# A change to a kernel

A Trainium2 kernel in Tile for eight cores. Each change is traced through the code before it is run; then its result is given, and at the end why.

## The inputs

From the reference program:

~~~python
kernel_name = 'mk_adj_preln_d4_adj_r2_d5c449'
~~~

The reference program's inputs, by name, type and shape, before any split over the cores:

~~~text
x: bfloat16 [8192, 64]
adj: bfloat16 [8192, 8192]
L0_gnn_u: bfloat16 [8192, 64]
L1_gnn_W: bfloat16 [64, 128]
L2_gnn_t: bfloat16 [1]
L3_gnn_W0: bfloat16 [64, 64]
L3_gnn_b0: bfloat16 [64]
L3_gnn_W1: bfloat16 [64, 64]
L3_gnn_b1: bfloat16 [64]
L3_gnn_W2: bfloat16 [64, 64]
L3_gnn_b2: bfloat16 [64]
~~~

## The kernel

This version passes the check below.

~~~python
import concourse.bass as bass
import concourse.tile as tile
from concourse import mybir
from concourse.masks import make_identity
ALU = mybir.AluOpType
ACT = mybir.ActivationFunctionType
AX = mybir.AxisListType
F32 = mybir.dt.float32
BF16 = mybir.dt.bfloat16
GROUPS = [list(range(8))]
D = 64
NT = 8
PAIRS = [(0, 2), (2, 2), (4, 2), (6, 2)]
FINE = [(0, 2), (2, 2), (4, 2), (6, 1), (7, 1)]
def input_shard_spec():
    row = ("core_a", "core_b", "hbm")
    return {"adj": (row, None), "x": (row, None), "L0_gnn_u": (row, None)}
def kernel(tc, ins, outs):
    nc = tc.nc
    adj, x, u, out = ins["adj"], ins["x"], ins["L0_gnn_u"], outs[0]
    E = mybir.EngineType
    with (
        tc.sbuf_pool(name="const", bufs=1) as cpool,
        tc.sbuf_pool(name="adjt", bufs=1) as apool,
        tc.sbuf_pool(name="hall", bufs=2) as hpool,
        tc.sbuf_pool(name="work", bufs=1) as wpool,
        tc.psum_pool(name="acc", bufs=6) as accp,
        tc.psum_pool(name="misc", bufs=2) as miscp,
        tc.sbuf_pool(name="stage", bufs=6) as spool,
        tc.manual_schedule(engines={E.PE, E.DVE, E.Activation, E.Pool, E.SP}),
    ):
        xb = wpool.tile([128, 8, D], BF16, name="xb")
        ub = wpool.tile([128, 8, D], BF16, name="ub")
        nc.sync.dma_start(out=xb[:].rearrange("p s f -> p (s f)"), in_=x.rearrange("(p s) f -> p (s f)", s=8))
        nc.sync.dma_start(out=ub[:].rearrange("p s f -> p (s f)"), in_=u.rearrange("(p s) f -> p (s f)", s=8))
        adjv = adj.rearrange("(g b s) (r q c) -> s q g b r c", g=4, b=32, s=8, r=8, q=4)
        at = [apool.tile([128, 8192], BF16, name=f"at_{t}") for t in range(8)]
        def load(t, g):
            st = spool.tile([128, 8, 256], BF16, name="st")
            for q in range(4):
                nc.sync.dma_start(out=st[32 * q : 32 * q + 32], in_=adjv[t, q, g])
            return st
        def transpose_in(t, g, st):
            src = st[:].bitcast(F32).rearrange("p r (a cb) -> p r cb a", cb=4)
            dst = at[t][:].bitcast(F32).rearrange("p (r cb g b) -> p r cb g b", r=8, cb=4, g=4)
            nc.vector.transpose(out=dst[:, :, :, g, :], in_=src)
        eps = cpool.tile([128, 1], F32, name="eps")
        nc.vector.memset(eps[:], 1e-5)
        warm = cpool.tile([128, 1], F32, name="warm")
        nc.scalar.activation(out=warm[:], in_=eps[:], func=ACT.Abs_reciprocal_sqrt, bias=eps[:])
        id32 = cpool.tile([128, 128], F32, name="id32")
        make_identity(nc, id32[:])
        wl1 = cpool.tile([64, 128], BF16, name="wl1")
        w0b = cpool.tile([64, 64], BF16, name="w0b")
        w1b = cpool.tile([64, 64], BF16, name="w1b")
        w2b = cpool.tile([64, 64], BF16, name="w2b")
        bb = cpool.tile([64, 3], BF16, name="bb")
        nc.gpsimd.dma_start(out=wl1[:], in_=ins["L1_gnn_W"][:, :])
        nc.gpsimd.dma_start(out=w0b[:], in_=ins["L3_gnn_W0"][:, :])
        nc.gpsimd.dma_start(out=w1b[:], in_=ins["L3_gnn_W1"][:, :])
        nc.gpsimd.dma_start(out=w2b[:], in_=ins["L3_gnn_W2"][:, :])
        for k in range(3):
            nc.gpsimd.dma_start(out=bb[:, k : k + 1], in_=ins[f"L3_gnn_b{k}"].rearrange("(p o) -> p o", o=1))
        h0m = wpool.tile([128, 8, D + 1], BF16, name="h0m")
        nc.gpsimd.memset(h0m[:, :, D : D + 1], 1.0)
        keep = wpool.tile([128, 8, D], F32, name="keep")
        nc.gpsimd.tensor_scalar(
            out=keep[:], in0=ub[:], scalar1=0.1, scalar2=1.0 / 0.9, op0=ALU.is_ge, op1=ALU.mult
        )
        def bc(ap, n):
            return ap.unsqueeze(2).to_broadcast([128, n, D])
        def center(src, xc, n):
            mean = wpool.tile([128, n], F32, name=f"mean{n}", bufs=4 if n == 2 else 2)
            nc.vector.tensor_reduce(out=mean[:], in_=src, axis=AX.X, op=ALU.add)
            nc.vector.scalar_tensor_tensor(
                out=xc, in0=bc(mean[:], n), scalar=-1.0 / D, in1=src, op0=ALU.mult, op1=ALU.add
            )
        def variance(xc, var, n):
            for k in range(n):
                junk = wpool.tile([128, D], F32, name="junk", bufs=2)
                nc.scalar.activation(
                    out=junk[:], in_=xc[:, k, :], func=ACT.Square, scale=0.125, accum_out=var[:, k : k + 1]
                )
        def rsqrt(var):
            nc.scalar.activation(out=var, in_=var, func=ACT.Abs_reciprocal_sqrt, bias=eps[:])
        class Exchange:
            def __init__(self, pieces, f=D):
                self.pieces, self.f = pieces, f
                self.tiles = []
                for i, (s0, n) in enumerate(pieces):
                    if n == 8:
                        self.tiles.append(hpool.tile([128, 8, n * f], BF16, name="hbig", bufs=1))
                    elif i < 3:
                        self.tiles.append(hpool.tile([128, 8, n * f], BF16, name=f"hq{i}"))
                    elif i == 3:
                        last = hpool.tile([128, 2 * 8 * f], BF16, name="hq3")
                        if n == 2:
                            self.tiles.append(last[:].rearrange("p (r f) -> p r f", r=8))
                        else:
                            for h in range(2):
                                self.tiles.append(
                                    last[:, h * 8 * f : (h + 1) * 8 * f].rearrange("p (r f) -> p r f", r=8)
                                )
                self.cm = tc.collective(
                    replica_groups=GROUPS, shared_outs=[t[:] for t in self.tiles], sems=len(pieces)
                )
                self.cc = self.cm.__enter__()
                self.where = {s0 + k: (i, k) for i, (s0, n) in enumerate(pieces) for k in range(n)}
            def send(self, i, src):
                inc = self.cc.remote_dma_broadcast_einops(
                    self.tiles[i][:], src, remote_sem=self.cc.sems[i], repeat="R p f -> S p R f"
                )
                self.cc.wait_inc(self.cc.sems[i], inc, acquire=[self.tiles[i][:]])
                if i == len(self.pieces) - 1:
                    self.cm.__exit__(None, None, None)
            def rhs(self, r, s):
                i, k = self.where[s]
                return self.tiles[i][:, r, k * self.f : (k + 1) * self.f]
        def lhs(t, r, s):
            v = at[t][:].rearrange("p (r cb m two) -> p r cb m two", r=8, cb=4, two=2)
            return v[:, r, s // 2, :, s % 2]
        class Acc:
            def __init__(self, groups, ex):
                self.ex, self.f, self.groups, self.where = ex, ex.f, groups, {}
                self.tiles = [None] * len(groups)
                for i, (t0, n) in enumerate(groups):
                    for k in range(n):
                        self.where[t0 + k] = (i, k)
                self.left = [n * 64 for _, n in groups]
            def mm(self, t, r, s):
                i, k = self.where[t]
                first = self.tiles[i] is None
                if first:
                    self.tiles[i] = accp.tile([128, self.groups[i][1], self.f], F32, name="acc")
                self.left[i] -= 1
                nc.tensor.matmul(
                    self.tiles[i][:, k, :], lhsT=lhs(t, r, s), rhs=self.ex.rhs(r, s),
                    start=first, stop=self.left[i] == 0, skip_group_check=True,
                )
            def items(self, ts, ss):
                return [(self, t, r, s) for t in ts for r in range(8) for s in ss]
            def block(self, ts, ss):
                run(self.items(ts, ss))
        def run(items):
            for a, t, r, s in items:
                a.mm(t, r, s)
        class Project:
            def __init__(self, xc, w, cols, n):
                self.xc, self.w, self.cols, self.n = xc, w, cols, n
            def transpose(self):
                self.hps = miscp.tile([128, 512], F32, name="mps")
                for k in range(self.n):
                    nc.tensor.transpose(self.hps[0:64, k * 128 : (k + 1) * 128], self.xc[:, k, :], id32[:])
                self.hT = wpool.tile([64, 256], F32, name="hT", bufs=2)
                w = self.n * 128
                nc.scalar.activation(out=self.hT[:, 0:w], in_=self.hps[0:64, 0:w], func=ACT.Relu)
            def matmul(self):
                self.ops = miscp.tile([128, 512], F32, name="mps")
                c = self.cols
                for k in range(self.n):
                    nc.tensor.matmul(
                        self.ops[:, k * c : (k + 1) * c], lhsT=self.hT[:, k * 128 : (k + 1) * 128],
                        rhs=self.w, start=True, stop=True,
                    )
            def scaled(self, dst, rstd, c0):
                for k in range(self.n):
                    o = k * self.cols + c0
                    nc.scalar.activation(
                        out=dst[:, k, :], in_=self.ops[:, o : o + D], func=ACT.Identity, scale=rstd[:, k : k + 1]
                    )
        stages = {}
        xc0 = wpool.tile([128, 8, D], F32, name="xc0")
        sq0 = wpool.tile([128, 8, D], F32, name="sq0")
        v0 = wpool.tile([128, 8], F32, name="v0")
        center(xb[:], xc0[:], 8)
        nc.vector.scalar_tensor_tensor(
            out=sq0[:], in0=xc0[:], scalar=1.0 / D, in1=xc0[:], op0=ALU.mult, op1=ALU.mult
        )
        nc.vector.tensor_reduce(out=v0[:], in_=sq0[:], axis=AX.X, op=ALU.add)
        rsqrt(v0[:])
        nc.vector.scalar_tensor_tensor(
            out=sq0[:], in0=xc0[:], scalar=0.0, in1=keep[:], op0=ALU.max, op1=ALU.mult
        )
        nc.vector.tensor_tensor(out=h0m[:, :, 0:D], in0=sq0[:], in1=bc(v0[:], 8), op=ALU.mult)
        ex0 = Exchange([(0, 8)], D + 1)
        ex0.send(0, h0m[:].rearrange("p s f -> p (s f)"))
        ex1 = Exchange(FINE)
        wl1f = cpool.tile([64, 128], F32, name="wl1f")
        w0f = cpool.tile([64, 64], F32, name="w0f")
        w1f = cpool.tile([64, 64], F32, name="w1f")
        w2f = cpool.tile([64, 64], F32, name="w2f")
        for dst, src in ((wl1f, wl1), (w0f, w0b), (w1f, w1b), (w2f, w2b)):
            nc.scalar.copy(out=dst[:], in_=src[:])
        bbc = cpool.tile([64, 3, 128], F32, name="bbc")
        nc.scalar.copy(out=bbc[:], in_=bb[:].unsqueeze(2).to_broadcast([64, 3, 128]))
        w2t = cpool.tile([64, 64], F32, name="w2t")
        wab = cpool.tile([64, 128], F32, name="wab")
        t1 = cpool.tile([64, 64], F32, name="t1")
        wg = cpool.tile([64, 64], F32, name="wg")
        cb = cpool.tile([128, 3, D], F32, name="cb")
        def weights():
            wps = miscp.tile([128, 512], F32, name="mps")
            nc.tensor.transpose(wps[0:64, 0:64], w2f[:], id32[0:64, 0:64])
            nc.tensor.transpose(wps[0:64, 64:128], wl1f[:, 0:64], id32[0:64, 0:64])
            nc.tensor.transpose(wps[0:64, 128:192], wl1f[:, 64:128], id32[0:64, 0:64])
            nc.scalar.copy(out=w2t[:], in_=wps[0:64, 0:64])
            nc.scalar.copy(out=wab[:], in_=wps[0:64, 64:192])
            wps2 = miscp.tile([128, 512], F32, name="mps")
            nc.tensor.matmul(wps2[0:64, 0:64], lhsT=w1f[:], rhs=w2t[:], start=True, stop=True)
            nc.scalar.copy(out=t1[:], in_=wps2[0:64, 0:64])
            wps3 = miscp.tile([128, 512], F32, name="mps")
            nc.tensor.matmul(wps3[0:64, 0:64], lhsT=w0f[:], rhs=t1[:], start=True, stop=True)
            nc.scalar.copy(out=wg[:], in_=wps3[0:64, 0:64])
            wps4 = miscp.tile([128, 512], F32, name="mps")
            nc.tensor.matmul(wps4[:, 0:64], lhsT=bbc[:, 0, :], rhs=t1[:], start=True, stop=True)
            nc.tensor.matmul(wps4[:, 64:128], lhsT=bbc[:, 1, :], rhs=w2t[:], start=True, stop=True)
            nc.tensor.matmul(wps4[:, 128:192], lhsT=bbc[:, 2, :], rhs=id32[0:64, 0:64], start=True, stop=True)
            nc.scalar.copy(out=cb[:].rearrange("p k f -> p (k f)"), in_=wps4[:, 0:192])
            nc.gpsimd.tensor_scalar(out=cb[:, 2, :], in0=cb[:, 2, :], scalar1=1.0, scalar2=None, op0=ALU.add)
        xf = wpool.tile([128, 8, D], F32, name="xf")
        rdeg = wpool.tile([128, 8], F32, name="rdeg")
        self1 = wpool.tile([128, 8, D], F32, name="self1")
        acc0 = Acc(FINE, ex0)
        acc1 = Acc(PAIRS, ex1)
        post = {}
        def l0_center(i):
            s0, n = FINE[i]
            a = acc0.tiles[i]
            sl = slice(s0, s0 + n)
            nc.vector.tensor_tensor(out=xf[:, sl, :], in0=xb[:, sl, :], in1=a[:, :, 0:D], op=ALU.add)
            xc = wpool.tile([128, n, D], F32, name=f"xc{n}", bufs=4 if n == 2 else 2)
            center(xf[:, sl, :], xc[:], n)
            var = wpool.tile([128, n], F32, name=f"var{n}", bufs=4)
            variance(xc, var, n)
            nc.vector.tensor_scalar(
                out=rdeg[:, sl].unsqueeze(2), in0=a[:, :, D : D + 1], scalar1=1.0, scalar2=None, op0=ALU.max
            )
            nc.vector.reciprocal(out=rdeg[:, sl], in_=rdeg[:, sl])
            post[i] = (Project(xc, wab[:], 2 * D, n), var)
        def l0_transpose(i):
            p, var = post[i]
            p.transpose()
            rsqrt(var[:])
        def l0_send(i):
            p, var = post[i]
            s0, n = FINE[i]
            p.matmul()
            g1 = wpool.tile([128, n, D], BF16, name=f"g{n}", bufs=4 if n == 2 else 2)
            p.scaled(g1, var, D)
            ex1.send(i, g1[:].rearrange("p s f -> p (s f)"))
            p.scaled(self1[:, s0 : s0 + n, :], var, 0)
        def tile_in(t, mid=None, at_g=3):
            sts = [load(t, g) for g in range(4)]
            for g in range(4):
                if mid is not None and g == at_g:
                    l0_center(mid)
                transpose_in(t, g, sts[g])
            if mid is not None:
                l0_transpose(mid)
                l0_send(mid)
            acc0.block([t], range(8))
        J0, J1, J2 = (0, 1), (2, 3), (4, 5)
        weights()
        tile_in(0)
        tile_in(1)
        tile_in(2, 0)
        tile_in(3)
        acc1.block([0, 1], J0)
        tile_in(4, 1)
        acc1.block([2, 3, 4], J0)
        tile_in(5)
        acc1.block([0, 1, 2, 3], J1)
        acc1.block([5], J0)
        acc1.block([4, 5], J1)
        tile_in(6, 2)
        acc1.block([6], J0)
        acc1.block([6], J1)
        acc1.block([0, 1, 2], J2)
        tile_in(7, 3, 2)
        fill = acc1.items([3], J2) + acc1.items(range(4), (6,)) + acc1.items([7], J0)
        l0_center(4)
        run(fill[:32])
        l0_transpose(4)
        run(fill[32:48])
        l0_send(4)
        run(fill[48:])
        acc1.block(range(4), (7,))
        acc1.block([4, 5], (4, 5, 6, 7))
        acc1.block([6], (4, 5, 6, 7))
        acc1.block([7], range(2, 8))
        ex2 = Exchange(PAIRS)
        h2f = wpool.tile([128, 8, D], F32, name="h2f")
        def interleave(chains):
            for _, _, f in sorted((t, i, f) for i, c in enumerate(chains) for t, f in c):
                f()
        def l1_post(i):
            s0, n = PAIRS[i]
            sl = slice(s0, s0 + n)
            tmp = wpool.tile([128, n, D], F32, name="hx", bufs=4)
            xc = wpool.tile([128, n, D], F32, name="xc2", bufs=4)
            var = wpool.tile([128, n], F32, name="var2", bufs=4)
            mean = wpool.tile([128, n], F32, name="mean2", bufs=4)
            h2b = wpool.tile([128, n, D], BF16, name="g2", bufs=4)
            v = nc.vector
            def finish():
                v.scalar_tensor_tensor(
                    out=h2b[:], in0=xc[:], scalar=0.0, in1=bc(var[:], n), op0=ALU.max, op1=ALU.mult
                )
                ex2.send(i, h2b[:].rearrange("p s f -> p (s f)"))
            def spread():
                variance(xc, var, n)
                rsqrt(var[:])
            steps = [
                (0.0, lambda: v.tensor_tensor(out=tmp[:], in0=acc1.tiles[i][:], in1=bc(rdeg[:, sl], n), op=ALU.mult)),
                (0.33, lambda: v.tensor_tensor(out=tmp[:], in0=tmp[:], in1=self1[:, sl, :], op=ALU.add)),
                (0.66, lambda: v.scalar_tensor_tensor(
                    out=xf[:, sl, :], in0=tmp[:], scalar=0.0, in1=xf[:, sl, :], op0=ALU.max, op1=ALU.add)),
                (0.99, lambda: v.tensor_reduce(out=mean[:], in_=xf[:, sl, :], axis=AX.X, op=ALU.add)),
                (1.32, lambda: v.scalar_tensor_tensor(
                    out=xc[:], in0=bc(mean[:], n), scalar=-1.0 / D, in1=xf[:, sl, :], op0=ALU.mult, op1=ALU.add)),
                (1.33, spread),
                (2.5, finish),
                (3.7, lambda: v.scalar_tensor_tensor(
                    out=h2f[:, sl, :], in0=xc[:], scalar=0.0, in1=bc(var[:], n), op0=ALU.max, op1=ALU.mult)),
                (3.9, lambda: v.scalar_tensor_tensor(
                    out=xf[:, sl, :], in0=h2f[:, sl, :], scalar=-0.1, in1=xf[:, sl, :], op0=ALU.mult, op1=ALU.add)),
            ]
            return [(t + 0.9 * i, f) for t, f in steps]
        interleave([l1_post(i) for i in range(4)])
        ex3 = Exchange(PAIRS)
        acc2 = Acc(PAIRS, ex2)
        def l2_center(i):
            s0, n = PAIRS[i]
            sl = slice(s0, s0 + n)
            xc = wpool.tile([128, n, D], F32, name="xc2", bufs=4)
            var = wpool.tile([128, n], F32, name="var2", bufs=4)
            post[i] = (Project(xc, wg[:], D, n), var)
            mean = wpool.tile([128, n], F32, name="mean2", bufs=4)
            v = nc.vector
            return [
                (0.5 * i, lambda: v.tensor_reduce(out=mean[:], in_=xf[:, sl, :], axis=AX.X, op=ALU.add)),
                (0.5 * i + 0.33, lambda: v.scalar_tensor_tensor(
                    out=xc[:], in0=bc(mean[:], n), scalar=-1.0 / D, in1=xf[:, sl, :], op0=ALU.mult, op1=ALU.add)),
                (0.5 * i + 0.34, lambda: variance(xc, var, n)),
            ]
        def l2_send(i):
            p, var = post[i]
            n = p.n
            p.matmul()
            g3 = wpool.tile([128, n, D], BF16, name=f"g{n}", bufs=4 if n == 2 else 2)
            p.scaled(g3, var, 0)
            ex3.send(i, g3[:].rearrange("p s f -> p (s f)"))
        interleave([l2_center(i) for i in range(4)])
        acc2.block(range(8), (0, 1))
        def square(t):
            for hf in range(2):
                a = at[t][:, hf * 4096 : (hf + 1) * 4096]
                if t in (0, 3, 6):
                    nc.scalar.activation(out=a, in_=a, func=ACT.Square)
                else:
                    nc.vector.tensor_tensor(out=a, in0=a, in1=a, op=ALU.mult)
        def l2_post(i):
            s0, n = PAIRS[i]
            sl = slice(s0, s0 + n)
            pr = wpool.tile([128, n, D], F32, name="hx", bufs=4)
            nc.vector.scalar_tensor_tensor(
                out=pr[:], in0=acc2.tiles[i][:], scalar=-0.01, in1=h2f[:, sl, :], op0=ALU.mult, op1=ALU.mult
            )
            dot = wpool.tile([128, n], F32, name="dot", bufs=2)
            nc.vector.tensor_reduce(out=dot[:], in_=pr[:], axis=AX.X, op=ALU.add)
            nc.vector.tensor_tensor(out=xf[:, sl, :], in0=xf[:, sl, :], in1=bc(dot[:], n), op=ALU.add)
            nc.vector.tensor_tensor(
                out=xf[:, sl, :], in0=xf[:, sl, :], in1=cb[:, 2, :].unsqueeze(1).to_broadcast([128, n, D]), op=ALU.add
            )
        acc2.block([0], range(2, 8))
        fill = acc2.items(range(1, 8), range(2, 8))
        l0_transpose(0)
        run(fill[:16])
        l0_transpose(1)
        run(fill[16:24])
        l2_send(0)
        run(fill[24:32])
        l2_send(1)
        run(fill[32:40])
        l0_transpose(2)
        run(fill[40:56])
        l0_transpose(3)
        run(fill[56:64])
        l2_send(2)
        run(fill[64:72])
        l2_send(3)
        run(fill[72:])
        for t, i in ((0, None), (1, None), (2, 0), (3, None), (4, 1), (5, 2), (6, 3), (7, None)):
            square(t)
            if i is not None:
                l2_post(i)
        def bias_send(acc, l, nxt, i):
            s0, n = PAIRS[i]
            z = wpool.tile([128, n, D], BF16, name=f"g{n}", bufs=4 if n == 2 else 2)
            nc.vector.tensor_tensor(
                out=z[:], in0=acc.tiles[i][:], in1=cb[:, l, :].unsqueeze(1).to_broadcast([128, n, D]), op=ALU.add
            )
            nxt.send(i, z[:].rearrange("p s f -> p (s f)"))
        acc3a = Acc(PAIRS, ex3)
        exa = Exchange(PAIRS)
        for i in range(4):
            for t in ((1, 0), (2, 3), (4, 5), (7, 6))[i]:
                acc3a.block([t], range(8))
            bias_send(acc3a, 0, exa, i)
        acc3b = Acc(PAIRS, exa)
        exb = Exchange(PAIRS)
        acc3b.block(range(8), (0, 1))
        acc3b.block(range(8), (2, 3))
        for i in range(4):
            acc3b.block([2 * i], range(4, 8))
            acc3b.block([2 * i + 1], range(4, 8))
            bias_send(acc3b, 1, exb, i)
        acc3c = Acc(FINE, exb)
        exc = Exchange(FINE)
        outv = out.rearrange("(r p s) f -> p r s f", r=8, s=8)
        acc3c.block(range(8), (0, 1))
        for i, (s0, n) in enumerate(FINE):
            for t in range(s0, s0 + n):
                acc3c.block([t], range(2, 8))
            y = wpool.tile([128, n, D], BF16, name=f"g{n}", bufs=4 if n == 2 else 2)
            nc.vector.tensor_tensor(out=y[:], in0=acc3c.tiles[i][:], in1=xf[:, s0 : s0 + n, :], op=ALU.add)
            exc.send(i, y[:].rearrange("p s f -> p (s f)"))
            nc.sync.dma_start(
                out=outv[:, :, s0 : s0 + n, :],
                in_=exc.tiles[i].rearrange("p r (s f) -> p r s f", s=n),
            )
~~~

## The check

Each version is built for the chip and then run in the instruction-level simulator with its race detector on. The run must end, and the outputs must be finite and agree with the reference within bounds. A version can fail by a data race, a semaphore race, a deadlock, NaN or inf, wrong values, a read of memory that it has not written, or a refusal by the build. The simulator fills memory that was never written with NaN and refuses most reads of bytes that still belong to an earlier tile. Tile gives a tile its slot at its first write; tiles of one tag take their slots in the order in which the code first writes them, while other ready work may be reordered; a deadlock over slots is found when the kernel is built.

## Change 1, to the kernel above

~~~diff
--- before.py
+++ after.py
@@ -11,7 +11,9 @@
 D = 64
 NT = 8
 PAIRS = [(0, 2), (2, 2), (4, 2), (6, 2)]
-FINE = [(0, 2), (2, 2), (4, 2), (6, 1), (7, 1)]
+SINGLES = [(t, 1) for t in range(8)]
+HEAD = [(0, 1), (1, 1), (2, 2), (4, 2), (6, 2)]
+TAIL = [(0, 4), (4, 2), (6, 1), (7, 1)]
 def input_shard_spec():
     row = ("core_a", "core_b", "hbm")
     return {"adj": (row, None), "x": (row, None), "L0_gnn_u": (row, None)}
@@ -24,9 +26,9 @@
         tc.sbuf_pool(name="adjt", bufs=1) as apool,
         tc.sbuf_pool(name="hall", bufs=2) as hpool,
         tc.sbuf_pool(name="work", bufs=1) as wpool,
-        tc.psum_pool(name="acc", bufs=6) as accp,
-        tc.psum_pool(name="misc", bufs=2) as miscp,
-        tc.sbuf_pool(name="stage", bufs=6) as spool,
+        tc.psum_pool(name="acc", bufs=5) as accp,
+        tc.psum_pool(name="misc", bufs=3) as miscp,
+        tc.sbuf_pool(name="stage", bufs=7) as spool,
         tc.manual_schedule(engines={E.PE, E.DVE, E.Activation, E.Pool, E.SP}),
     ):
         xb = wpool.tile([128, 8, D], BF16, name="xb")
@@ -63,14 +65,14 @@
             nc.gpsimd.dma_start(out=bb[:, k : k + 1], in_=ins[f"L3_gnn_b{k}"].rearrange("(p o) -> p o", o=1))
         h0m = wpool.tile([128, 8, D + 1], BF16, name="h0m")
         nc.gpsimd.memset(h0m[:, :, D : D + 1], 1.0)
-        keep = wpool.tile([128, 8, D], F32, name="keep")
+        keep = wpool.tile([128, 8, D], F32, name="h2f")
         nc.gpsimd.tensor_scalar(
             out=keep[:], in0=ub[:], scalar1=0.1, scalar2=1.0 / 0.9, op0=ALU.is_ge, op1=ALU.mult
         )
         def bc(ap, n):
             return ap.unsqueeze(2).to_broadcast([128, n, D])
         def center(src, xc, n):
-            mean = wpool.tile([128, n], F32, name=f"mean{n}", bufs=4 if n == 2 else 2)
+            mean = wpool.tile([128, n], F32, name=f"mean{n}", bufs=4 if n < 8 else 1)
             nc.vector.tensor_reduce(out=mean[:], in_=src, axis=AX.X, op=ALU.add)
             nc.vector.scalar_tensor_tensor(
                 out=xc, in0=bc(mean[:], n), scalar=-1.0 / D, in1=src, op0=ALU.mult, op1=ALU.add
@@ -87,30 +89,28 @@
             def __init__(self, pieces, f=D):
                 self.pieces, self.f = pieces, f
                 self.tiles = []
-                for i, (s0, n) in enumerate(pieces):
-                    if n == 8:
-                        self.tiles.append(hpool.tile([128, 8, n * f], BF16, name="hbig", bufs=1))
-                    elif i < 3:
-                        self.tiles.append(hpool.tile([128, 8, n * f], BF16, name=f"hq{i}"))
-                    elif i == 3:
-                        last = hpool.tile([128, 2 * 8 * f], BF16, name="hq3")
-                        if n == 2:
-                            self.tiles.append(last[:].rearrange("p (r f) -> p r f", r=8))
-                        else:
-                            for h in range(2):
-                                self.tiles.append(
-                                    last[:, h * 8 * f : (h + 1) * 8 * f].rearrange("p (r f) -> p r f", r=8)
-                                )
+                whole = any(n > 2 for _, n in pieces)
+                if whole:
+                    big = hpool.tile([128, 8, 8 * f], BF16, name=f"hbig", bufs=1, padded_shape=[128, 8, 8 * (D + 1)])
+                    self.big = big
+                for s0, n in pieces:
+                    if whole:
+                        self.tiles.append(big[:, :, s0 * f : (s0 + n) * f])
+                        continue
+                    if n == 2 or s0 % 2 == 0:
+                        last = hpool.tile([128, 2 * 8 * f], BF16, name=f"hq{s0 // 2}")
+                    o = (s0 % 2) * 8 * f
+                    self.tiles.append(last[:, o : o + n * 8 * f].rearrange("p (r f) -> p r f", r=8))
                 self.cm = tc.collective(
-                    replica_groups=GROUPS, shared_outs=[t[:] for t in self.tiles], sems=len(pieces)
+                    replica_groups=GROUPS, shared_outs=list(self.tiles), sems=len(pieces)
                 )
                 self.cc = self.cm.__enter__()
                 self.where = {s0 + k: (i, k) for i, (s0, n) in enumerate(pieces) for k in range(n)}
             def send(self, i, src):
                 inc = self.cc.remote_dma_broadcast_einops(
-                    self.tiles[i][:], src, remote_sem=self.cc.sems[i], repeat="R p f -> S p R f"
+                    self.tiles[i], src, remote_sem=self.cc.sems[i], repeat="R p f -> S p R f"
                 )
-                self.cc.wait_inc(self.cc.sems[i], inc, acquire=[self.tiles[i][:]])
+                self.cc.wait_inc(self.cc.sems[i], inc, acquire=[self.tiles[i]])
                 if i == len(self.pieces) - 1:
                     self.cm.__exit__(None, None, None)
             def rhs(self, r, s):
@@ -120,7 +120,8 @@
             v = at[t][:].rearrange("p (r cb m two) -> p r cb m two", r=8, cb=4, two=2)
             return v[:, r, s // 2, :, s % 2]
         class Acc:
-            def __init__(self, groups, ex):
+            def __init__(self, groups, ex, pool=accp):
+                self.pool = pool
                 self.ex, self.f, self.groups, self.where = ex, ex.f, groups, {}
                 self.tiles = [None] * len(groups)
                 for i, (t0, n) in enumerate(groups):
@@ -131,7 +132,12 @@
                 i, k = self.where[t]
                 first = self.tiles[i] is None
                 if first:
-                    self.tiles[i] = accp.tile([128, self.groups[i][1], self.f], F32, name="acc")
+                    n = self.groups[i][1]
+                    if self.pool is miscp:
+                        bank = miscp.tile([128, 512], F32, name="mps")
+                    else:
+                        bank = accp.tile([128, 512], F32, name="acc")
+                    self.tiles[i] = bank[:, 0 : n * self.f].rearrange("p (k f) -> p k f", k=n)
                 self.left[i] -= 1
                 nc.tensor.matmul(
                     self.tiles[i][:, k, :], lhsT=lhs(t, r, s), rhs=self.ex.rhs(r, s),
@@ -169,8 +175,8 @@
                         out=dst[:, k, :], in_=self.ops[:, o : o + D], func=ACT.Identity, scale=rstd[:, k : k + 1]
                     )
         stages = {}
-        xc0 = wpool.tile([128, 8, D], F32, name="xc0")
-        sq0 = wpool.tile([128, 8, D], F32, name="sq0")
+        xc0 = wpool.tile([128, 8, D], F32, name="self1")
+        sq0 = wpool.tile([128, 8, D], F32, name="xf")
         v0 = wpool.tile([128, 8], F32, name="v0")
         center(xb[:], xc0[:], 8)
         nc.vector.scalar_tensor_tensor(
@@ -184,7 +190,7 @@
         nc.vector.tensor_tensor(out=h0m[:, :, 0:D], in0=sq0[:], in1=bc(v0[:], 8), op=ALU.mult)
         ex0 = Exchange([(0, 8)], D + 1)
         ex0.send(0, h0m[:].rearrange("p s f -> p (s f)"))
-        ex1 = Exchange(FINE)
+        ex1 = Exchange(SINGLES)
         wl1f = cpool.tile([64, 128], F32, name="wl1f")
         w0f = cpool.tile([64, 64], F32, name="w0f")
         w1f = cpool.tile([64, 64], F32, name="w1f")
@@ -220,15 +226,15 @@
         xf = wpool.tile([128, 8, D], F32, name="xf")
         rdeg = wpool.tile([128, 8], F32, name="rdeg")
         self1 = wpool.tile([128, 8, D], F32, name="self1")
-        acc0 = Acc(FINE, ex0)
-        acc1 = Acc(PAIRS, ex1)
+        acc0 = Acc(SINGLES, ex0, miscp)
+        acc1 = Acc(HEAD, ex1)
         post = {}
         def l0_center(i):
-            s0, n = FINE[i]
+            s0, n = SINGLES[i]
             a = acc0.tiles[i]
             sl = slice(s0, s0 + n)
             nc.vector.tensor_tensor(out=xf[:, sl, :], in0=xb[:, sl, :], in1=a[:, :, 0:D], op=ALU.add)
-            xc = wpool.tile([128, n, D], F32, name=f"xc{n}", bufs=4 if n == 2 else 2)
+            xc = wpool.tile([128, n, D], F32, name=f"xc{n}", bufs=4)
             center(xf[:, sl, :], xc[:], n)
             var = wpool.tile([128, n], F32, name=f"var{n}", bufs=4)
             variance(xc, var, n)
@@ -243,65 +249,58 @@
             rsqrt(var[:])
         def l0_send(i):
             p, var = post[i]
-            s0, n = FINE[i]
+            s0, n = SINGLES[i]
             p.matmul()
-            g1 = wpool.tile([128, n, D], BF16, name=f"g{n}", bufs=4 if n == 2 else 2)
+            g1 = wpool.tile([128, n, D], BF16, name=f"g{n}", bufs=4)
             p.scaled(g1, var, D)
             ex1.send(i, g1[:].rearrange("p s f -> p (s f)"))
             p.scaled(self1[:, s0 : s0 + n, :], var, 0)
-        def tile_in(t, mid=None, at_g=3):
+        weights()
+        for t in range(8):
             sts = [load(t, g) for g in range(4)]
             for g in range(4):
-                if mid is not None and g == at_g:
-                    l0_center(mid)
+                if t > 0 and g == 2:
+                    l0_center(t - 1)
                 transpose_in(t, g, sts[g])
-            if mid is not None:
-                l0_transpose(mid)
-                l0_send(mid)
+            if t > 0:
+                l0_transpose(t - 1)
+                l0_send(t - 1)
             acc0.block([t], range(8))
-        J0, J1, J2 = (0, 1), (2, 3), (4, 5)
-        weights()
-        tile_in(0)
-        tile_in(1)
-        tile_in(2, 0)
-        tile_in(3)
-        acc1.block([0, 1], J0)
-        tile_in(4, 1)
-        acc1.block([2, 3, 4], J0)
-        tile_in(5)
-        acc1.block([0, 1, 2, 3], J1)
-        acc1.block([5], J0)
-        acc1.block([4, 5], J1)
-        tile_in(6, 2)
-        acc1.block([6], J0)
-        acc1.block([6], J1)
-        acc1.block([0, 1, 2], J2)
-        tile_in(7, 3, 2)
-        fill = acc1.items([3], J2) + acc1.items(range(4), (6,)) + acc1.items([7], J0)
-        l0_center(4)
-        run(fill[:32])
-        l0_transpose(4)
-        run(fill[32:48])
-        l0_send(4)
-        run(fill[48:])
-        acc1.block(range(4), (7,))
-        acc1.block([4, 5], (4, 5, 6, 7))
-        acc1.block([6], (4, 5, 6, 7))
-        acc1.block([7], range(2, 8))
-        ex2 = Exchange(PAIRS)
+            if 1 <= t <= 6:
+                fill = acc1.items([t], range(t - 1)) + acc1.items(range(t + 1), [t - 1])
+                keep_back = 32 if t == 6 else 0
+                run(fill[: len(fill) - keep_back])
+                held = fill[len(fill) - keep_back :]
+        fill = held + acc1.items(range(6), [6])
+        l0_center(7)
+        run(fill[:36])
+        l0_transpose(7)
+        run(fill[36:52])
+        l0_send(7)
+        run(fill[52:])
+        acc1.block([0, 1, 2, 3, 4, 5], [7])
+        acc1.block([6], [6, 7])
+        acc1.block([7], range(8))
+        ex2 = Exchange(HEAD)
         h2f = wpool.tile([128, 8, D], F32, name="h2f")
         def interleave(chains):
             for _, _, f in sorted((t, i, f) for i, c in enumerate(chains) for t, f in c):
                 f()
         def l1_post(i):
-            s0, n = PAIRS[i]
+            s0, n = HEAD[i]
             sl = slice(s0, s0 + n)
-            tmp = wpool.tile([128, n, D], F32, name="hx", bufs=4)
-            xc = wpool.tile([128, n, D], F32, name="xc2", bufs=4)
-            var = wpool.tile([128, n], F32, name="var2", bufs=4)
-            mean = wpool.tile([128, n], F32, name="mean2", bufs=4)
-            h2b = wpool.tile([128, n, D], BF16, name="g2", bufs=4)
+            tmp = wpool.tile([128, n, D], F32, name=f"hx{n}", bufs=4)
+            xc = wpool.tile([128, n, D], F32, name=f"xc{n}", bufs=4)
+            var = wpool.tile([128, n], F32, name=f"var{n}", bufs=4)
+            mean = wpool.tile([128, n], F32, name=f"mean{n}", bufs=4 if n < 8 else 1)
+            h2b = wpool.tile([128, n, D], BF16, name=f"g{n}", bufs=4)
             v = nc.vector
+            def weigh():
+                for k in range(n):
+                    v.scalar_tensor_tensor(
+                        out=tmp[:, k, :], in0=acc1.tiles[i][:, k, :], scalar=rdeg[:, s0 + k : s0 + k + 1],
+                        in1=self1[:, s0 + k, :], op0=ALU.mult, op1=ALU.add,
+                    )
             def finish():
                 v.scalar_tensor_tensor(
                     out=h2b[:], in0=xc[:], scalar=0.0, in1=bc(var[:], n), op0=ALU.max, op1=ALU.mult
@@ -311,22 +310,21 @@
                 variance(xc, var, n)
                 rsqrt(var[:])
             steps = [
-                (0.0, lambda: v.tensor_tensor(out=tmp[:], in0=acc1.tiles[i][:], in1=bc(rdeg[:, sl], n), op=ALU.mult)),
-                (0.33, lambda: v.tensor_tensor(out=tmp[:], in0=tmp[:], in1=self1[:, sl, :], op=ALU.add)),
-                (0.66, lambda: v.scalar_tensor_tensor(
+                (0.0, weigh),
+                (0.36, lambda: v.scalar_tensor_tensor(
                     out=xf[:, sl, :], in0=tmp[:], scalar=0.0, in1=xf[:, sl, :], op0=ALU.max, op1=ALU.add)),
-                (0.99, lambda: v.tensor_reduce(out=mean[:], in_=xf[:, sl, :], axis=AX.X, op=ALU.add)),
-                (1.32, lambda: v.scalar_tensor_tensor(
+                (0.69, lambda: v.tensor_reduce(out=mean[:], in_=xf[:, sl, :], axis=AX.X, op=ALU.add)),
+                (1.02, lambda: v.scalar_tensor_tensor(
                     out=xc[:], in0=bc(mean[:], n), scalar=-1.0 / D, in1=xf[:, sl, :], op0=ALU.mult, op1=ALU.add)),
-                (1.33, spread),
-                (2.5, finish),
-                (3.7, lambda: v.scalar_tensor_tensor(
+                (1.03, spread),
+                (2.2 if n == 2 else 1.9, finish),
+                (4.0, lambda: v.scalar_tensor_tensor(
                     out=h2f[:, sl, :], in0=xc[:], scalar=0.0, in1=bc(var[:], n), op0=ALU.max, op1=ALU.mult)),
-                (3.9, lambda: v.scalar_tensor_tensor(
+                (4.2, lambda: v.scalar_tensor_tensor(
                     out=xf[:, sl, :], in0=h2f[:, sl, :], scalar=-0.1, in1=xf[:, sl, :], op0=ALU.mult, op1=ALU.add)),
             ]
-            return [(t + 0.9 * i, f) for t, f in steps]
-        interleave([l1_post(i) for i in range(4)])
+            return [(t + (0.27 * i if i < 2 else 0.9 * i - 0.9), f) for t, f in steps]
+        interleave([l1_post(i) for i in range(5)])
         ex3 = Exchange(PAIRS)
         acc2 = Acc(PAIRS, ex2)
         def l2_center(i):
@@ -347,7 +345,7 @@
             p, var = post[i]
             n = p.n
             p.matmul()
-            g3 = wpool.tile([128, n, D], BF16, name=f"g{n}", bufs=4 if n == 2 else 2)
+            g3 = wpool.tile([128, n, D], BF16, name=f"g{n}", bufs=4)
             p.scaled(g3, var, 0)
             ex3.send(i, g3[:].rearrange("p s f -> p (s f)"))
         interleave([l2_center(i) for i in range(4)])
@@ -362,9 +360,9 @@
         def l2_post(i):
             s0, n = PAIRS[i]
             sl = slice(s0, s0 + n)
-            pr = wpool.tile([128, n, D], F32, name="hx", bufs=4)
+            pr = wpool.tile([128, n, D], F32, name="hx2", bufs=4)
             nc.vector.scalar_tensor_tensor(
-                out=pr[:], in0=acc2.tiles[i][:], scalar=-0.01, in1=h2f[:, sl, :], op0=ALU.mult, op1=ALU.mult
+                out=pr[:], in0=acc2.tiles[i], scalar=-0.01, in1=h2f[:, sl, :], op0=ALU.mult, op1=ALU.mult
             )
             dot = wpool.tile([128, n], F32, name="dot", bufs=2)
             nc.vector.tensor_reduce(out=dot[:], in_=pr[:], axis=AX.X, op=ALU.add)
@@ -396,9 +394,9 @@
                 l2_post(i)
         def bias_send(acc, l, nxt, i):
             s0, n = PAIRS[i]
-            z = wpool.tile([128, n, D], BF16, name=f"g{n}", bufs=4 if n == 2 else 2)
+            z = wpool.tile([128, n, D], BF16, name=f"g{n}", bufs=4)
             nc.vector.tensor_tensor(
-                out=z[:], in0=acc.tiles[i][:], in1=cb[:, l, :].unsqueeze(1).to_broadcast([128, n, D]), op=ALU.add
+                out=z[:], in0=acc.tiles[i], in1=cb[:, l, :].unsqueeze(1).to_broadcast([128, n, D]), op=ALU.add
             )
             nxt.send(i, z[:].rearrange("p s f -> p (s f)"))
         acc3a = Acc(PAIRS, ex3)
@@ -415,15 +413,15 @@
             acc3b.block([2 * i], range(4, 8))
             acc3b.block([2 * i + 1], range(4, 8))
             bias_send(acc3b, 1, exb, i)
-        acc3c = Acc(FINE, exb)
-        exc = Exchange(FINE)
+        acc3c = Acc(TAIL, exb)
+        exc = Exchange(TAIL)
         outv = out.rearrange("(r p s) f -> p r s f", r=8, s=8)
         acc3c.block(range(8), (0, 1))
-        for i, (s0, n) in enumerate(FINE):
+        for i, (s0, n) in enumerate(TAIL):
             for t in range(s0, s0 + n):
                 acc3c.block([t], range(2, 8))
-            y = wpool.tile([128, n, D], BF16, name=f"g{n}", bufs=4 if n == 2 else 2)
-            nc.vector.tensor_tensor(out=y[:], in0=acc3c.tiles[i][:], in1=xf[:, s0 : s0 + n, :], op=ALU.add)
+            y = wpool.tile([128, n, D], BF16, name=f"g{n}", bufs=4 if n <= 2 else 1)
+            nc.vector.tensor_tensor(out=y[:], in0=acc3c.tiles[i], in1=xf[:, s0 : s0 + n, :], op=ALU.add)
             exc.send(i, y[:].rearrange("p s f -> p (s f)"))
             nc.sync.dma_start(
                 out=outv[:, :, s0 : s0 + n, :],
~~~

### Trace

1. Hunks in order.
 - `FINE` is replaced by `SINGLES` (8×1), `HEAD` (1,1,2,2,2) and `TAIL` (4,2,1,1).
 - PSUM pools become acc 5 and misc 3; stage goes 6→7.
 - `keep` takes tag `h2f`; `mean{n}` bufs change.
 - `Exchange` lays out `hbig` slices (padded) or `hq{s0//2}` halves; `tiles[i]` are now views.
 - `Acc` gets a pool and whole-bank tiles.
 - `xc0` takes tag `self1`, `sq0` takes tag `xf`.
 - ex1 and acc0 use SINGLES, acc1 and ex2 use HEAD; acc0 uses tag `mps`.
 - `tile_in` becomes a loop with `held`.
 - `l1_post` gets `weigh`, tags `hx{n}`/`xc{n}`/`var{n}`/`g{n}`, and new times.
 - `l2_post` uses `hx2`; `g{n}` bufs change; the tail uses TAIL with `g4`.

2. PSUM space. acc 5 + misc 3 = 8 banks, and each `[128, 512]` F32 tile is 2048 B, one bank. The widest group is `(0, 4)`: 4·64 = 256 columns; acc0 uses 65. This fits exactly.

3. SBUF bytes per partition. at: 8·16384 = 131072. hall: 8·520·2 = 8320, plus 4 tags × 2 × 2048 = 16384. stage: 7·4096 = 28672. Subtotal 184448.
 Work: xb, ub 2048; h0m about 1056; h2f, xf, self1 6144; junk 512; xc1 1024; xc2 2048; hT 2048; hx1 1024; hx2 2048; g2 1024; g1 512; g4 512; small tiles about 21·32 = 672. Sum 20672.
 Const: about 6112. Total about 211232 against 208 KiB = 212992, so about 1.7 KiB remains. Three aliased 2048 B tiles pay for the new stage slot, leaving growth near 0.3 KiB. It fits on the printed tiles.

4. Do the shared tags clash? `keep` and `xc0` are last read by the `op0=ALU.max` instruction into `sq0`; `sq0` is last read by the `h0m` write. The new `xf` is first written in `l0_center(0)`, which waits for acc0, hence ex0, hence `h0m`. `self1` is first written by `p.scaled` and `h2f` at l1, both later. Writes within each tag follow code order, and each old tile has all its readers before the new first write. No cycle forms.

5. The `mps` rotation with three slots. First writes: wps s0, wps2 s1, wps3 s2, wps4 s0, A0 s1, hps0 s2, ops0 s0, A1 s1, hps1 s2, ops1 s0, and so on. A1 needs A0 released: A0's last readers are in `l0_center(0)` (`xf` and `rdeg`), which depend only on A0's matmuls and earlier DVE work. hps1 needs the Relu of hps0. ops1 needs both `p.scaled` of trip 0, ACT instructions that do not wait on later PE work. Last trip: A7, then hps7 and ops7 after `l0_center(7)`, the same pattern. Could PE stall for ever? No edge points forward, so no.

6. acc1 coverage. t=1: `items([1], range(0))` is empty, then rows 0,1 with s=0. t=2: row 2 s=0, then rows 0–2 s=1. t=6: row 6 s=0..4, then rows 0–6 s=5; the last 32 items are held. For t<6 `keep_back` is 0, so `fill[: len(fill)]` runs all and held is empty. After the loop: held, rows 0–5 s=6 (80 items in total), rows 0–5 s=7, row 6 s=6,7, row 7 all eight. Every row gets 8·8 = 64 products, and `left` reaches zero.
 Is a source used before its send? Column t−1 follows `l0_send(t-1)`; s=6 follows trip 7; s=7 follows `l0_send(7)`, called before `fill[52:]`. Each `wait_inc` precedes its readers.

7. Accumulation bits. Only the first matmul of a group carries `start`. The Trainium skill's PSUM page says that this clears bits over the whole bank and quadrants, so the other columns of a 2- or 4-wide group overwrite at first touch and then add. Different groups lie in different banks, so no second start clears an open group.

8. `acc` slots, five of them. acc1 holds all five. acc2 needs four: `weigh` reads and frees acc1. acc3a takes the fifth, then slots freed by `l2_post`, which is issued earlier on DVE. acc3b opens four at once and waits for `bias_send(acc3a, ...)`, all of which depend only on earlier PE work. acc3c likewise. No deadlock.

9. Exchange layout. SINGLES: s0=0 allocates `hq0` with o=0; s0=1 keeps `last`, o = 512, and columns 512:1024 are disjoint. HEAD piece (1,1) reuses hq0, and (2,2) allocates hq1. ex0: n=8>2, so `big[:, :, 0:520]`. TAIL: `big` is `[128,8,512]`, slices 0:256, 256:384, 384:448, 448:512. `rhs` indexes the piece by k within its own width, which matches. The hq tags alternate slots: ex1 0, ex2 1, ex3 0, exa 1, exb 0. ex3 follows acc1's last read of ex1 in code.
 Does the strided sharing of `hbig` by four `shared_outs` race? Peers write piece 1 while the output DMA reads piece 0; in each row r the byte ranges 0:512 and 512:768 are disjoint. A coarse tracker could only add an ordering: the DMA of piece 0 needs only `sems[0]`. The internals of `collective` are not printed; nothing shown makes a cycle.

10. `weigh` on VectorE: in0 from PSUM, in1 from SBUF, and a `[128,1]` SBUF pointer scalar, all from partition 0. One PSUM tensor input is allowed, and the start quadrants match. `rdeg` columns 0..7 are each written by `l0_center`, and `self1` by each `l0_send`.

11. l1 chains. Offsets are 0, 0.27, 0.9, 1.8, 2.7. Finish times: 1.9, 2.17, 3.1, 4.0, 4.9, so the last piece is sent last and `__exit__` falls after every send. Within a chain, finish (1.9 or 2.2) follows spread (1.03), and `h2f` at 4.0 precedes the `xf` update at 4.2. Times within a chain are distinct, so the sort never compares functions. xc2: three l1 tiles, then four l2 tiles in four slots; the last l1 readers are earlier on DVE. xc1, var1 and g1 rotate over four, freed by PE, ACT and send completion.

12. Tail. y for piece 0 is `g4` `[128,4,64]`; `xf[:, 0:4]` and the output slice match; `(s f)` splits 256 as 4·64. Bufs per tag agree everywhere: g1 and g2 four, g4 one, mean1 and mean2 four.

13. Weighing. No certain fault is met. The riskiest new access is the interleaved `hbig` pieces of exc, closed by `big[:, :, s0 * f : (s0 + n) * f]` being disjoint in each row, with one semaphore per piece. The narrow SBUF margin comes second. The forecast is a pass.

Verdict before the run: it passes the check (chance of passing: 78 in 100).

### Result

The version passed the check.

## Why change 1 passed

A near version was refused by the build:

~~~text
ValueError: Not enough space for pool "stage" with 24 kb per partition, max_allocated=0 in MemoryType.SB. There was 23.5625 kb per partition left
Pool allocated at kernel.py:42
~~~

From that version to this one:

~~~diff
--- before.py
+++ after.py
@@ -29,5 +29,5 @@
         tc.psum_pool(name="acc", bufs=5) as accp,
         tc.psum_pool(name="misc", bufs=3) as miscp,
-        tc.sbuf_pool(name="stage", bufs=6) as spool,
+        tc.sbuf_pool(name="stage", bufs=7) as spool,
         tc.manual_schedule(engines={E.PE, E.DVE, E.Activation, E.Pool, E.SP}),
     ):
@@ -66,5 +66,5 @@
         h0m = wpool.tile([128, 8, D + 1], BF16, name="h0m")
         nc.gpsimd.memset(h0m[:, :, D : D + 1], 1.0)
-        keep = wpool.tile([128, 8, D], F32, name="keep")
+        keep = wpool.tile([128, 8, D], F32, name="h2f")
         nc.gpsimd.tensor_scalar(
             out=keep[:], in0=ub[:], scalar1=0.1, scalar2=1.0 / 0.9, op0=ALU.is_ge, op1=ALU.mult
@@ -176,6 +176,6 @@
                     )
         stages = {}
-        xc0 = wpool.tile([128, 8, D], F32, name="xc0")
-        sq0 = wpool.tile([128, 8, D], F32, name="sq0")
+        xc0 = wpool.tile([128, 8, D], F32, name="self1")
+        sq0 = wpool.tile([128, 8, D], F32, name="xf")
         v0 = wpool.tile([128, 8], F32, name="v0")
         center(xb[:], xc0[:], 8)
~~~

The tightest place is SBUF. The near version had 23.5625 KiB left for "stage" and needed 24 KiB (six slots of 8·256·2 = 4096 B), so it was 448 B short. There `keep`, `xc0` and `sq0` had tags of their own, 8·64·4 = 2048 B each.

This version gives them `name="h2f"`, `name="self1"` and `name="xf"`, tags that later tiles need anyway. That frees 6144 B, so 30272 B are left, and seven stage slots take 28672 B: 1600 B remain. The seventh slot makes the need 448 + 4096 = 4544 B, so two aliases (4096 B) would not have been enough. The rule, from the code and the message: a pool takes `bufs` slots per tag, and the SBUF pools that are open together must fit together.

The aliasing is safe by lifetime. `keep` and `xc0` are last read by the `op0=ALU.max` instruction, and `sq0` by the write of `h0m[:, :, 0:D]`. The new `xf` is first written in `l0_center(0)`, which reads acc0, hence ex0, hence `h0m`. `self1` and `h2f` come later still. The old kernel kept the three tiles apart and needed no such order. On a chip: not run.

The trace in hindsight. Step 3 decided it, with step 4 for the lifetimes. Recounted: step 3's 184448 + 20672 + 6112 = 211232 and its growth of 288 B hold. Its remainder of 1760 B on the printed tiles is 160 B above the 1600 B that the message implies; no printed line accounts for those bytes. Steps 4, 5 and 8 (tag lifetimes and PSUM rotation) are borne out by the clean build and run. Step 9 rested on the unprinted internals of `collective`; the pass settles for the simulator that the `hbig` pieces of exc do not clash, and nothing for a chip.

To carry over. When a change adds a pool slot and pays for it by giving early tiles the tags of later ones, add up the pools in bytes, and check that each early tile's last read comes before the later tile's first write.
